# One-hot table lookup moved to the first two field pairs, with its scratch buffers placed inside feat and prod and its steps reordered across the engines

A Trainium2 kernel in raw Bass, reviewed for correctness before it was run.

## The reference

~~~python
import numpy as np
import jax
import jax.numpy as jnp
def _softmax(x, axis=-1):
    return jax.nn.softmax(x, axis=axis)
def _gelu(x):
    return jax.nn.gelu(x, approximate=True)
def _silu(x):
    return jax.nn.silu(x)
def _sigmoid(x):
    return jax.nn.sigmoid(x)
def _layernorm(x, axis=-1, eps=1e-05):
    m = jnp.mean(x, axis=axis, keepdims=True)
    v = jnp.var(x, axis=axis, keepdims=True)
    return (x - m) / jnp.sqrt(v + eps)
def _scatter_add(tgt, idx, src, axis=0):
    return tgt.at[idx].add(src)
def _segment_sum(src, seg, n):
    return jax.ops.segment_sum(src, seg, n)
kernel_name = 'mk_dlrm_tower_d1_rec_r8_a5b8d8'
def setup_inputs(seed: int=0):
    np.random.seed(seed)
    _w = jnp.asarray
    def _rec_inputs():
        import jax
        import jax.numpy as jnp
        _tk = jax.random.key(seed)
        dense_ctx = jax.random.normal(jax.random.fold_in(_tk, 190), (512, 16), jnp.float32)
        ids = jnp.stack([jax.random.randint(jax.random.fold_in(_tk, 200 + f), (512,), 0, v, jnp.int32) for f, v in enumerate([1250, 1250, 1250, 1000, 12500, 12500, 1000, 1250, 125000, 1000, 1000, 1250, 1250, 1000, 12500, 12500, 1000, 12500, 1000, 125000, 12500, 1000, 1000, 12500, 1000, 12500, 12500, 1000, 1250, 12500, 1000, 12500])], axis=1)
        tbl_0 = 0.05 * jax.random.normal(jax.random.fold_in(_tk, 500 + 0), (1250, 64), jnp.float32)
        tbl_1 = 0.05 * jax.random.normal(jax.random.fold_in(_tk, 500 + 1), (1250, 64), jnp.float32)
        tbl_2 = 0.05 * jax.random.normal(jax.random.fold_in(_tk, 500 + 2), (1250, 64), jnp.float32)
        tbl_3 = 0.05 * jax.random.normal(jax.random.fold_in(_tk, 500 + 3), (1000, 64), jnp.float32)
        tbl_4 = 0.05 * jax.random.normal(jax.random.fold_in(_tk, 500 + 4), (12500, 64), jnp.float32)
        tbl_5 = 0.05 * jax.random.normal(jax.random.fold_in(_tk, 500 + 5), (12500, 64), jnp.float32)
        tbl_6 = 0.05 * jax.random.normal(jax.random.fold_in(_tk, 500 + 6), (1000, 64), jnp.float32)
        tbl_7 = 0.05 * jax.random.normal(jax.random.fold_in(_tk, 500 + 7), (1250, 64), jnp.float32)
        tbl_8 = 0.05 * jax.random.normal(jax.random.fold_in(_tk, 500 + 8), (125000, 64), jnp.float32)
        tbl_9 = 0.05 * jax.random.normal(jax.random.fold_in(_tk, 500 + 9), (1000, 64), jnp.float32)
        tbl_10 = 0.05 * jax.random.normal(jax.random.fold_in(_tk, 500 + 10), (1000, 64), jnp.float32)
        tbl_11 = 0.05 * jax.random.normal(jax.random.fold_in(_tk, 500 + 11), (1250, 64), jnp.float32)
        tbl_12 = 0.05 * jax.random.normal(jax.random.fold_in(_tk, 500 + 12), (1250, 64), jnp.float32)
        tbl_13 = 0.05 * jax.random.normal(jax.random.fold_in(_tk, 500 + 13), (1000, 64), jnp.float32)
        tbl_14 = 0.05 * jax.random.normal(jax.random.fold_in(_tk, 500 + 14), (12500, 64), jnp.float32)
        tbl_15 = 0.05 * jax.random.normal(jax.random.fold_in(_tk, 500 + 15), (12500, 64), jnp.float32)
        tbl_16 = 0.05 * jax.random.normal(jax.random.fold_in(_tk, 500 + 16), (1000, 64), jnp.float32)
        tbl_17 = 0.05 * jax.random.normal(jax.random.fold_in(_tk, 500 + 17), (12500, 64), jnp.float32)
        tbl_18 = 0.05 * jax.random.normal(jax.random.fold_in(_tk, 500 + 18), (1000, 64), jnp.float32)
        tbl_19 = 0.05 * jax.random.normal(jax.random.fold_in(_tk, 500 + 19), (125000, 64), jnp.float32)
        tbl_20 = 0.05 * jax.random.normal(jax.random.fold_in(_tk, 500 + 20), (12500, 64), jnp.float32)
        tbl_21 = 0.05 * jax.random.normal(jax.random.fold_in(_tk, 500 + 21), (1000, 64), jnp.float32)
        tbl_22 = 0.05 * jax.random.normal(jax.random.fold_in(_tk, 500 + 22), (1000, 64), jnp.float32)
        tbl_23 = 0.05 * jax.random.normal(jax.random.fold_in(_tk, 500 + 23), (12500, 64), jnp.float32)
        tbl_24 = 0.05 * jax.random.normal(jax.random.fold_in(_tk, 500 + 24), (1000, 64), jnp.float32)
        tbl_25 = 0.05 * jax.random.normal(jax.random.fold_in(_tk, 500 + 25), (12500, 64), jnp.float32)
        tbl_26 = 0.05 * jax.random.normal(jax.random.fold_in(_tk, 500 + 26), (12500, 64), jnp.float32)
        tbl_27 = 0.05 * jax.random.normal(jax.random.fold_in(_tk, 500 + 27), (1000, 64), jnp.float32)
        tbl_28 = 0.05 * jax.random.normal(jax.random.fold_in(_tk, 500 + 28), (1250, 64), jnp.float32)
        tbl_29 = 0.05 * jax.random.normal(jax.random.fold_in(_tk, 500 + 29), (12500, 64), jnp.float32)
        tbl_30 = 0.05 * jax.random.normal(jax.random.fold_in(_tk, 500 + 30), (1000, 64), jnp.float32)
        tbl_31 = 0.05 * jax.random.normal(jax.random.fold_in(_tk, 500 + 31), (12500, 64), jnp.float32)
        _rk = jax.random.fold_in(_tk, 7)
        W_top1 = 0.0441942 * jax.random.normal(jax.random.fold_in(_tk, 801), (512, 512), jnp.float32)
        W_top2 = 0.0441942 * jax.random.normal(jax.random.fold_in(_tk, 802), (512, 256), jnp.float32)
        W_top3 = 0.0625 * jax.random.normal(jax.random.fold_in(_tk, 803), (256, 1), jnp.float32)
        b_top1 = jnp.zeros((512,), jnp.float32)
        b_top2 = jnp.zeros((256,), jnp.float32)
        return (dense_ctx, ids, tbl_0, tbl_1, tbl_2, tbl_3, tbl_4, tbl_5, tbl_6, tbl_7, tbl_8, tbl_9, tbl_10, tbl_11, tbl_12, tbl_13, tbl_14, tbl_15, tbl_16, tbl_17, tbl_18, tbl_19, tbl_20, tbl_21, tbl_22, tbl_23, tbl_24, tbl_25, tbl_26, tbl_27, tbl_28, tbl_29, tbl_30, tbl_31, W_top1, b_top1, W_top2, b_top2, W_top3)
    dense_ctx, ids, tbl_0, tbl_1, tbl_2, tbl_3, tbl_4, tbl_5, tbl_6, tbl_7, tbl_8, tbl_9, tbl_10, tbl_11, tbl_12, tbl_13, tbl_14, tbl_15, tbl_16, tbl_17, tbl_18, tbl_19, tbl_20, tbl_21, tbl_22, tbl_23, tbl_24, tbl_25, tbl_26, tbl_27, tbl_28, tbl_29, tbl_30, tbl_31, W_top1, b_top1, W_top2, b_top2, W_top3 = _rec_inputs()
    def _L0_rec_setup():
        import jax, jax.numpy as jnp
        import numpy as np
        B = 256
        NUM_FIELDS = 32
        EMBED = 64
        P = NUM_FIELDS * (NUM_FIELDS - 1) // 2
        _ROW, _COL = np.triu_indices(NUM_FIELDS, k=1)
        ROW_IDX = jnp.asarray(_ROW, dtype=jnp.int32)
        COL_IDX = jnp.asarray(_COL, dtype=jnp.int32)
        key = jax.random.key(seed)
        k1, k2 = jax.random.split(key)
        emb_inputs = jax.random.normal(k1, (B, NUM_FIELDS, EMBED), dtype=jnp.float32)
        fan_in = P * EMBED
        fan_out = EMBED
        std = float(np.sqrt(2.0 / (fan_in + fan_out)))
        kernel = jax.random.normal(k2, (EMBED, P, EMBED), dtype=jnp.float32) * std
        return {'emb_inputs': emb_inputs, 'kernel': kernel}
    _L0_rec_all = _L0_rec_setup()
    _L0_rec_in = {k: v for k, v in _L0_rec_all.items() if k in ('kernel',)}
    del _L0_rec_all
    return {'dense_ctx': dense_ctx, 'ids': ids, 'tbl_0': tbl_0, 'tbl_1': tbl_1, 'tbl_2': tbl_2, 'tbl_3': tbl_3, 'tbl_4': tbl_4, 'tbl_5': tbl_5, 'tbl_6': tbl_6, 'tbl_7': tbl_7, 'tbl_8': tbl_8, 'tbl_9': tbl_9, 'tbl_10': tbl_10, 'tbl_11': tbl_11, 'tbl_12': tbl_12, 'tbl_13': tbl_13, 'tbl_14': tbl_14, 'tbl_15': tbl_15, 'tbl_16': tbl_16, 'tbl_17': tbl_17, 'tbl_18': tbl_18, 'tbl_19': tbl_19, 'tbl_20': tbl_20, 'tbl_21': tbl_21, 'tbl_22': tbl_22, 'tbl_23': tbl_23, 'tbl_24': tbl_24, 'tbl_25': tbl_25, 'tbl_26': tbl_26, 'tbl_27': tbl_27, 'tbl_28': tbl_28, 'tbl_29': tbl_29, 'tbl_30': tbl_30, 'tbl_31': tbl_31, 'W_top1': W_top1, 'b_top1': b_top1, 'W_top2': W_top2, 'b_top2': b_top2, 'W_top3': W_top3, 'L0_rec_kernel': _L0_rec_in['kernel']}
def reference(dense_ctx, ids, tbl_0, tbl_1, tbl_2, tbl_3, tbl_4, tbl_5, tbl_6, tbl_7, tbl_8, tbl_9, tbl_10, tbl_11, tbl_12, tbl_13, tbl_14, tbl_15, tbl_16, tbl_17, tbl_18, tbl_19, tbl_20, tbl_21, tbl_22, tbl_23, tbl_24, tbl_25, tbl_26, tbl_27, tbl_28, tbl_29, tbl_30, tbl_31, W_top1, b_top1, W_top2, b_top2, W_top3, L0_rec_kernel):
    import jax
    import jax.numpy as jnp
    def _L0_rec_ref(emb_inputs, kernel):
        import jax, jax.numpy as jnp
        import numpy as np
        B = 256
        NUM_FIELDS = 32
        EMBED = 64
        P = NUM_FIELDS * (NUM_FIELDS - 1) // 2
        _ROW, _COL = np.triu_indices(NUM_FIELDS, k=1)
        ROW_IDX = jnp.asarray(_ROW, dtype=jnp.int32)
        COL_IDX = jnp.asarray(_COL, dtype=jnp.int32)
        p = emb_inputs[:, ROW_IDX]
        q = emb_inputs[:, COL_IDX]
        return jnp.einsum('bne,hne,bnh->bn', p, kernel, q)
    e = jnp.stack([tbl_0[ids[:, 0]], tbl_1[ids[:, 1]], tbl_2[ids[:, 2]], tbl_3[ids[:, 3]], tbl_4[ids[:, 4]], tbl_5[ids[:, 5]], tbl_6[ids[:, 6]], tbl_7[ids[:, 7]], tbl_8[ids[:, 8]], tbl_9[ids[:, 9]], tbl_10[ids[:, 10]], tbl_11[ids[:, 11]], tbl_12[ids[:, 12]], tbl_13[ids[:, 13]], tbl_14[ids[:, 14]], tbl_15[ids[:, 15]], tbl_16[ids[:, 16]], tbl_17[ids[:, 17]], tbl_18[ids[:, 18]], tbl_19[ids[:, 19]], tbl_20[ids[:, 20]], tbl_21[ids[:, 21]], tbl_22[ids[:, 22]], tbl_23[ids[:, 23]], tbl_24[ids[:, 24]], tbl_25[ids[:, 25]], tbl_26[ids[:, 26]], tbl_27[ids[:, 27]], tbl_28[ids[:, 28]], tbl_29[ids[:, 29]], tbl_30[ids[:, 30]], tbl_31[ids[:, 31]]], axis=1)
    z = _L0_rec_ref(e, L0_rec_kernel)
    z = z.reshape(z.shape[0], -1)
    h = jnp.concatenate([z, dense_ctx], axis=1)
    h = jnp.maximum(h @ W_top1 + b_top1, 0.0)
    h = jnp.maximum(h @ W_top2 + b_top2, 0.0)
    y = h @ W_top3
    return y
_drawn_inputs = setup_inputs
def setup_inputs(seed=0):
    import zlib
    import numpy as np
    out = dict(_drawn_inputs(seed))
    spreads = {'b_top1': (0.0, 0.1), 'b_top2': (0.0, 0.1)}
    factors = {'tbl_0': 8.0,
     'tbl_1': 8.0,
     'tbl_2': 8.0,
     'tbl_3': 8.0,
     'tbl_4': 8.0,
     'tbl_5': 8.0,
     'tbl_6': 8.0,
     'tbl_7': 8.0,
     'tbl_8': 8.0,
     'tbl_9': 8.0,
     'tbl_10': 8.0,
     'tbl_11': 8.0,
     'tbl_12': 8.0,
     'tbl_13': 8.0,
     'tbl_14': 8.0,
     'tbl_15': 8.0,
     'tbl_16': 8.0,
     'tbl_17': 8.0,
     'tbl_18': 8.0,
     'tbl_19': 8.0,
     'tbl_20': 8.0,
     'tbl_21': 8.0,
     'tbl_22': 8.0,
     'tbl_23': 8.0,
     'tbl_24': 8.0,
     'tbl_25': 8.0,
     'tbl_26': 8.0,
     'tbl_27': 8.0,
     'tbl_28': 8.0,
     'tbl_29': 8.0,
     'tbl_30': 8.0,
     'tbl_31': 8.0,
     'L0_rec_kernel': 8.0}
    for name, (base, spread) in spreads.items():
        noise = np.random.default_rng([zlib.crc32(name.encode()), seed]).standard_normal(out[name].shape)
        drawn = base * np.exp(spread * noise) if base else spread * noise
        out[name] = jnp.asarray(drawn.astype(out[name].dtype))
    for name, factor in factors.items():
        out[name] = (out[name] * factor).astype(out[name].dtype)
    return out
~~~

## The kernel before

This version passed the check below.

~~~python
from contextlib import ExitStack
import numpy as np
import concourse.bass as bass
from concourse import mybir
F32 = mybir.dt.float32
F32R = mybir.dt.float32r
BF16 = mybir.dt.bfloat16
I32 = mybir.dt.int32
I16 = mybir.dt.int16
ALU = mybir.AluOpType
ACT = mybir.ActivationFunctionType
P = 128
FIELDS = 32
EMBED = 64
BATCH = 512
BT = BATCH // P
NK = FIELDS // 2
DENSE = 16
HID1, HID2 = 512, 256
M1, M2 = HID1 // P, HID2 // P
GROUPS = [(k, j) for k in range(NK) for j in range(k + 1)]
GROUP_C = [[2 * k, 2 * k + 1] if j < k else [2 * k + 1] for k, j in GROUPS]
TILES = [(g, i, c, GROUPS[g][1]) for g, cs in enumerate(GROUP_C) for i, c in enumerate(cs)]
FIRST_TILE = [next(t for t, x in enumerate(TILES) if x[0] == g) for g in range(len(GROUPS))]
NT = len(TILES)
GROUP_END = [sum(k + 1 for k in range(n + 1)) for n in range(NK)]
CHUNK = 16
BLOCKS = CHUNK // 2
NQ = NT // CHUNK
CC = BLOCKS * P
ZT = 64
NZ = NT // ZT
BATCH_T = 4
LOOKED_UP = [0, 3]
GATHERED = [k for k in range(NK) if k not in LOOKED_UP]
TP = 125
PARTS = 3
E_SLOTS, X_SLOTS, R_SLOTS, H_SLOTS, S_SLOTS, T_SLOTS, P_SLOTS = 4, 2, 3, 2, 5, 3, 7
O_SLOTS = 6
SUM_LAG = 2
Z_LAG = 2
X_LEAD = 13
def z_row(t, i):
    return t // ZT, 32 * (t % BATCH_T) + 2 * ((t % ZT) // BATCH_T) + i
def tile_fields(t):
    _, _, c, j = TILES[t]
    return [(2 * j, c), (2 * j + 1, c)]
def turn(k):
    return 0 if k == 0 else max((k - 1) ** 2, k * k - X_LEAD)
def split_turn(q):
    return q - 10 if q < 2 else 2 * q - 3 if q < S_SLOTS else CHUNK * (q - S_SLOTS + 1) + 2
def dlrm_tower(nc, dense_z, ids, ids_up, row_ids, tables, k_tiles, w1, w2, w3, b1, b2, out):
    rows = {f: tables[f].shape[0] // TP for k in LOOKED_UP for f in (2 * k, 2 * k + 1)}
    max_rows = max(rows.values())
    assert all(rows[f] * TP == tables[f].shape[0] for f in rows)
    lookups = {k: [(i, r) for r in range(max_rows) for i in range(2) if r < rows[2 * k + i]] for k in LOOKED_UP}
    first_lookup = {k: sum(len(lookups[n]) for n in LOOKED_UP if n < k) for k in LOOKED_UP}
    ctx = ExitStack()
    with ctx:
        def sb(name, shape, dt=F32):
            return ctx.enter_context(nc.sbuf_tensor(name, shape, dt))
        def ps(name, shape):
            return ctx.enter_context(nc.psum_tensor(name, shape, F32))
        def sem(name):
            return ctx.enter_context(nc.semaphore(name))
        ids_sb = sb("ids_sb", [P, BT, FIELDS], I32)
        emb = sb("emb", [P, E_SLOTS, BT, 2 * EMBED])
        table = sb("table", [TP, 2, max_rows * EMBED])
        parts = sb("parts", [TP, PARTS, 2, max_rows * EMBED], BF16)
        one_hot = sb("one_hot", [TP, O_SLOTS, BATCH], BF16)
        ids_short = sb("ids_short", [TP, len(rows), BATCH], I16)
        row_ids_sb = sb("row_ids_sb", [TP, len(rows), max_rows])
        ident = sb("ident", [P, P])
        ones_at = sb("ones_at", [P, 62])
        feat = sb("feat", [P, NK, BATCH])
        feat_hi = sb("feat_hi", [P, X_SLOTS, BATCH], F32R)
        feat_lo = sb("feat_lo", [P, X_SLOTS, BATCH], F32R)
        x_hi = sb("x_hi", [P, X_SLOTS, 2, BATCH], F32R)
        x_lo = sb("x_lo", [P, X_SLOTS, 2, BATCH], F32R)
        k_raw = sb("k_raw", [P, R_SLOTS, CC])
        k_hi = sb("k_hi", [P, H_SLOTS, CC], F32R)
        k_lo = sb("k_lo", [P, H_SLOTS, CC], F32R)
        k_st = sb("k_st", [P, S_SLOTS, 2, CC], F32R)
        prod = sb("prod", [P, P_SLOTS, 2, BATCH])
        z_sb = sb("z_sb", [P, NZ, BATCH])
        w1_sb = sb("w1_sb", [P, NZ, HID1])
        ids_wide = w1_sb[:].bitcast(I32)
        w2_sb = sb("w2_sb", [P, M1, HID2])
        w3_sb = sb("w3_sb", [P, M2])
        b1_sb = sb("b1_sb", [P, M1])
        b2_sb = sb("b2_sb", [P, M2])
        h1_sb = prod[:, 0:2, :, :].rearrange("p a b n -> p (a b) n")
        h2_sb = prod[:, 2, :, :]
        y_sb = sb("y_sb", [1, BATCH])
        t_ps = ps("t_ps", [P, T_SLOTS, 2, BATCH])
        z_ps = ps("z_ps", [P, BATCH])
        f_ps = ps("f_ps", [P, BATCH])
        ids_loaded = sem("ids_loaded")
        consts_made = sem("consts_made")
        zeroed = sem("zeroed")
        ids_wide_loaded = sem("ids_wide_loaded")
        ids_short_made = sem("ids_short_made")
        tables_loaded = sem("tables_loaded")
        part1_made = sem("part1_made")
        rest_made = sem("rest_made")
        part2_made = sem("part2_made")
        part3_made = sem("part3_made")
        one_hot_made = sem("one_hot_made")
        one_hot_used = sem("one_hot_used")
        gathered = [sem(f"gathered{i}") for i in range(E_SLOTS)]
        f_transposed = sem("f_transposed")
        f_copied = sem("f_copied")
        fl_made = sem("fl_made")
        xh_placed = sem("xh_placed")
        xl_placed = [sem(f"xl_placed{i}") for i in range(X_SLOTS)]
        k_loaded = [sem(f"k_loaded{i}") for i in range(R_SLOTS)]
        kh_made = sem("kh_made")
        kh_placed = sem("kh_placed")
        kl_made = sem("kl_made")
        kl_placed = [sem(f"kl_placed{i}") for i in range(S_SLOTS)]
        t_made = sem("t_made")
        p_made = sem("p_made")
        summed = sem("summed")
        z_made = sem("z_made")
        w_loaded = sem("w_loaded")
        h1_summed = sem("h1_summed")
        h1_made = sem("h1_made")
        h2_summed = sem("h2_summed")
        h2_made = sem("h2_made")
        y_summed = sem("y_summed")
        y_made = sem("y_made")
        y_stored = sem("y_stored")
        W_DMAS = 2 * NZ + 4
        def tiles_gone(eng, t):
            if t > 0:
                eng.wait_ge(t_made, TILES[t - 1][0] + 1)
        def x_slot_free(eng, k):
            if k >= X_SLOTS:
                eng.wait_ge(t_made, GROUP_END[k - X_SLOTS])
        block = ctx.enter_context(nc.Block())
        @block.sync
        def _(sp):
            sp.dma_start(ids_sb[:], ids.rearrange("(t p) f -> p t f", p=P)).then_inc(ids_loaded, 16)
            sp.dma_start(ids_wide, ids_up.broadcast_to([P, len(rows), BATCH])).then_inc(ids_wide_loaded, 16)
            sp.dma_start(row_ids_sb[:], row_ids).then_inc(ids_wide_loaded, 16)
            def load_tables(k):
                if k != LOOKED_UP[0]:
                    sp.wait_ge(part3_made, LOOKED_UP.index(k))
                for i in range(2):
                    f = 2 * k + i
                    sp.dma_start(table[:, i, 0:rows[f] * EMBED],
                                 tables[f].rearrange("(p r) e -> p (r e)", p=TP)).then_inc(tables_loaded, 16)
            def load_k(q):
                if q >= R_SLOTS:
                    sp.wait_ge(kl_made, q - R_SLOTS + 1)
                    sp.wait_ge(kh_placed, 2 * (q - R_SLOTS + 1))
                sp.dma_start(k_raw[:, q % R_SLOTS, :], k_tiles[q]).then_inc(k_loaded[q % R_SLOTS], 16)
            def place_k_lo(q):
                sp.wait_ge(kl_made, q + 1)
                tiles_gone(sp, CHUNK * (q - S_SLOTS + 1))
                s, r = q % S_SLOTS, q % H_SLOTS
                for side, to, of in ((0, slice(64, 128), slice(0, 64)), (1, slice(0, 64), slice(64, 128))):
                    sp.dma_start(k_st[to, s, side, :].bitcast(F32),
                                 k_lo[of, r, :].bitcast(F32)).then_inc(kl_placed[s], 16)
            def place_x_lo(k):
                sp.wait_ge(fl_made, k + 1)
                x_slot_free(sp, k)
                s = k % X_SLOTS
                for i in range(2):
                    for to in (slice(0, 64), slice(64, 128)):
                        sp.dma_start(x_lo[to, s, i, :].bitcast(F32),
                                     feat_lo[64 * i:64 * i + 64, s, :].bitcast(F32)).then_inc(xl_placed[s], 16)
            weights = [(to[:, n, :], of[:, n, :]) for n in range(NZ) for to, of in ((z_sb, dense_z), (w1_sb, w1))]
            weights += [(w2_sb[:], w2), (w3_sb[:], w3), (b1_sb[:], b1), (b2_sb[:], b2)]
            def load_weights():
                if len(weights) == 2 * NZ + 4:
                    sp.wait_ge(ids_short_made, len(LOOKED_UP))
                for to, of in weights[:2]:
                    sp.dma_start(to, of).then_inc(w_loaded, 16)
                del weights[:2]
            events = [(turn(k) + (2 if k > 7 else 0), 2, place_x_lo, k) for k in range(NK)]
            events += [(split_turn(q) + 3, 1, place_k_lo, q) for q in range(NQ)]
            events += [(-110 if k == LOOKED_UP[0] else -90, 0, load_tables, k) for k in LOOKED_UP]
            events += [(-100 if q < R_SLOTS else split_turn(q - R_SLOTS) + 4, 0, load_k, q) for q in range(NQ)]
            for _, _, step, n in sorted(events, key=lambda x: (x[0], x[1], x[3])):
                step(n)
                if step is place_x_lo:
                    load_weights()
            sp.wait_ge(y_made, 1)
            sp.dma_start(out.rearrange("b o -> o b"), y_sb[:]).then_inc(y_stored, 16)
            sp.wait_ge(y_stored, 16)
        @block.gpsimd
        def _(pool):
            pool.wait_ge(zeroed, 1)
            nc.gpsimd.affine_select(out=ident[:], in_=ident[:], compare_op=ALU.not_equal, fill=1.0,
                                    base=0, pattern=[[-1, P]], channel_multiplier=1).then_inc(consts_made, 1)
            pool.wait_ge(ids_loaded, 16)
            for n, k in enumerate(GATHERED):
                if n >= E_SLOTS:
                    pool.wait_ge(f_transposed, GATHERED[n - E_SLOTS] + 1)
                for i in range(2):
                    for t in range(BT):
                        f = 2 * k + i
                        pool.indirect_dma_start(
                            emb[:, n % E_SLOTS, t, EMBED * i:EMBED * (i + 1)], None, tables[f],
                            bass.IndirectOffsetOnAxis(ap=ids_sb[:, t, f:f + 1], axis=0),
                        ).then_inc(gathered[n % E_SLOTS], 16)
        @block.scalar
        def _(act):
            def split_x(k):
                s = k % X_SLOTS
                act.wait_ge(f_transposed, k + 1)
                if k >= X_SLOTS:
                    act.wait_ge(fl_made, k - X_SLOTS + 1)
                nc.scalar.activation(feat_hi[:, s, :], f_ps[:], ACT.Copy).then_inc(f_copied, 1)
                nc.scalar.activation(feat[:, k, :], f_ps[:], ACT.Copy).then_inc(f_copied, 1)
                x_slot_free(act, k)
                for i in range(2):
                    for to in (slice(0, 64), slice(64, 128)):
                        nc.scalar.activation(x_hi[to, s, i, :], f_ps[64 * i:64 * i + 64, :],
                                             ACT.Copy).then_inc(xh_placed, 1)
            def split_k(q):
                raw = k_raw[:, q % R_SLOTS, :]
                act.wait_ge(k_loaded[q % R_SLOTS], 16 * (q // R_SLOTS + 1))
                if q >= H_SLOTS:
                    act.wait_ge(kl_made, q - H_SLOTS + 1)
                nc.scalar.activation(k_hi[:, q % H_SLOTS, :], raw, ACT.Copy).then_inc(kh_made, 1)
                tiles_gone(act, CHUNK * (q - S_SLOTS + 1))
                for side, at in ((0, slice(0, 64)), (1, slice(64, 128))):
                    nc.scalar.activation(k_st[at, q % S_SLOTS, side, :], raw[at, :],
                                         ACT.Copy).then_inc(kh_placed, 1)
            def split_tables(k):
                n = LOOKED_UP.index(k)
                act.wait_ge(tables_loaded, 32 * (n + 1))
                if n > 0:
                    act.wait_ge(f_transposed, LOOKED_UP[n - 1] + 1)
                for i in range(2):
                    w = rows[2 * k + i] * EMBED
                    nc.scalar.activation(parts[:, 0, i, 0:w], table[:, i, 0:w], ACT.Copy).then_inc(part1_made, 1)
                for i in range(2):
                    w = rows[2 * k + i] * EMBED
                    act.wait_ge(rest_made, 2 * n + i + 1)
                    nc.scalar.activation(parts[:, 1, i, 0:w], table[:, i, 0:w], ACT.Copy).then_inc(part2_made, 1)
            events = [(turn(k), 1, split_x, k) for k in range(NK)]
            events += [(-20 if k == LOOKED_UP[0] else 0, 2, split_tables, k) for k in LOOKED_UP]
            events += [(split_turn(q), 0, split_k, q) for q in range(NQ)]
            for _, _, step, n in sorted(events, key=lambda x: (x[0], x[1], x[3])):
                step(n)
            act.wait_ge(w_loaded, 16 * W_DMAS)
            for m in range(0, M1, 2):
                act.wait_ge(h1_summed, m + 1)
                nc.scalar.activation(h1_sb[:, m, :], t_ps[:, m // 2, m % 2, :], ACT.Relu,
                                     bias=b1_sb[:, m:m + 1]).then_inc(h1_made, 1)
            act.wait_ge(h2_summed, 1)
            nc.scalar.activation(h2_sb[:, 0, :], t_ps[:, 2, 0, :], ACT.Relu,
                                 bias=b2_sb[:, 0:1]).then_inc(h2_made, 1)
            act.wait_ge(y_summed, 1)
            nc.scalar.activation(y_sb[:], f_ps[0:1, :], ACT.Copy).then_inc(y_made, 1)
        @block.vector
        def _(dve):
            nc.vector.memset(ident[:], 0.0).then_inc(zeroed, 1)
            nc.vector.memset(ones_at[:], 0.0).then_inc(zeroed, 1)
            dve.wait_ge(zeroed, 2)
            nc.vector.memset(ones_at[0:64, 30:31], 1.0).then_inc(consts_made, 1)
            nc.vector.memset(ones_at[64:128, 31:32], 1.0).then_inc(consts_made, 1)
            def rest_of_x(k):
                s = k % X_SLOTS
                dve.wait_ge(f_copied, 2 * (k + 1))
                if k >= X_SLOTS:
                    dve.wait_ge(xl_placed[s], 64 * (k // X_SLOTS))
                nc.vector.tensor_tensor(feat_lo[:, s, :], feat[:, k, :], feat_hi[:, s, :].bitcast(F32),
                                        ALU.subtract).then_inc(fl_made, 1)
            def rest_of_k(q):
                s = q % H_SLOTS
                dve.wait_ge(kh_made, q + 1)
                if q >= H_SLOTS:
                    n = q - H_SLOTS
                    dve.wait_ge(kl_placed[n % S_SLOTS], 32 * (n // S_SLOTS + 1))
                nc.vector.tensor_tensor(k_lo[:, s, :], k_raw[:, q % R_SLOTS, :], k_hi[:, s, :].bitcast(F32),
                                        ALU.subtract).then_inc(kl_made, 1)
            def make_one_hot(k, count):
                for n in range(first_lookup[k], first_lookup[k] + len(lookups[k]))[count]:
                    i, r = lookups[k][n - first_lookup[k]]
                    at = 2 * LOOKED_UP.index(k) + i
                    if n >= O_SLOTS:
                        dve.wait_ge(one_hot_used, n - O_SLOTS + 1)
                    nc.vector.tensor_scalar(one_hot[:, n % O_SLOTS, :], ids_short[:, at, :],
                                            row_ids_sb[:, at, r:r + 1], None,
                                            ALU.is_equal).then_inc(one_hot_made, 1)
            def begin_lookup(k):
                n = LOOKED_UP.index(k)
                dve.wait_ge(ids_wide_loaded, 32)
                nc.vector.tensor_copy(ids_short[:, 2 * n:2 * n + 2, :],
                                      ids_wide[0:TP, 2 * n:2 * n + 2, :]).then_inc(ids_short_made, 1)
                for i in range(2):
                    w = rows[2 * k + i] * EMBED
                    dve.wait_ge(part1_made, 2 * n + i + 1)
                    nc.vector.tensor_tensor(table[:, i, 0:w], table[:, i, 0:w], parts[:, 0, i, 0:w],
                                            ALU.subtract).then_inc(rest_made, 1)
                dve.wait_ge(ids_short_made, n + 1)
                make_one_hot(k, slice(0, 4))
                for i in range(2):
                    w = rows[2 * k + i] * EMBED
                    dve.wait_ge(part2_made, 2 * n + i + 1)
                    last = nc.vector.tensor_tensor(parts[:, 2, i, 0:w], table[:, i, 0:w], parts[:, 1, i, 0:w],
                                                   ALU.subtract)
                last.then_inc(part3_made, 1)
                make_one_hot(k, slice(4, O_SLOTS))
            def end_lookup(k):
                make_one_hot(k, slice(O_SLOTS, None))
            def make_z(n):
                dve.wait_ge(summed, ZT // BATCH_T * (n + 1))
                if n == 0:
                    dve.wait_ge(w_loaded, 16 * W_DMAS)
                nc.vector.tensor_tensor(z_sb[:, n, :], z_ps[:], z_sb[:, n, :],
                                        ALU.add).then_inc(z_made, 1)
            events = [(turn(k) + (2 if k > 7 else 0), 1, rest_of_x, k) for k in range(NK)]
            events += [(split_turn(q) + 2, 0, rest_of_k, q) for q in range(NQ)]
            events += [(ZT * (n + 1) + 4, 2, make_z, n) for n in range(NZ)]
            for k in LOOKED_UP:
                events.append((-20 if k == LOOKED_UP[0] else 0, 2, begin_lookup, k))
                events.append((-19 if k == LOOKED_UP[0] else turn(k), 0, end_lookup, k))
            events.sort(key=lambda x: (x[0], x[1], x[3]))
            for g, (k, j) in enumerate(GROUPS):
                while events and events[0][0] <= FIRST_TILE[g]:
                    _, _, step, n = events.pop(0)
                    step(n)
                dve.wait_ge(t_made, g + 1)
                if g >= P_SLOTS:
                    last = FIRST_TILE[g - P_SLOTS + 1] - 1
                    dve.wait_ge(summed, last // BATCH_T + 1)
                n = len(GROUP_C[g])
                nc.vector.tensor_tensor(
                    prod[:, g % P_SLOTS, 0:n, :], t_ps[:, g % T_SLOTS, 0:n, :],
                    feat[:, j:j + 1, :].broadcast_to([P, n, BATCH]), ALU.mult).then_inc(p_made, 1)
            for _, _, step, n in events:
                step(n)
            for m in range(1, M1, 2):
                dve.wait_ge(h1_summed, m + 1)
                nc.vector.tensor_scalar(h1_sb[:, m, :], t_ps[:, m // 2, m % 2, :], b1_sb[:, m:m + 1], 0.0,
                                        ALU.add, ALU.max).then_inc(h1_made, 1)
            dve.wait_ge(h2_summed, 2)
            nc.vector.tensor_scalar(h2_sb[:, 1, :], t_ps[:, 2, 1, :], b2_sb[:, 1:2], 0.0,
                                    ALU.add, ALU.max).then_inc(h2_made, 1)
        @block.tensor
        def _(pe):
            def look_up_fields(k):
                pe.wait_ge(part3_made, LOOKED_UP.index(k) + 1)
                if k > 0:
                    pe.wait_ge(xh_placed, 4 * k)
                done = first_lookup[k]
                for r in range(max_rows):
                    pair = [i for i, row in lookups[k] if row == r]
                    pe.wait_ge(one_hot_made, done + len(pair))
                    for part in range(PARTS):
                        for at, i in enumerate(pair):
                            last = nc.tensor.matmul(
                                f_ps[EMBED * i:EMBED * (i + 1), :], parts[:, part, i, EMBED * r:EMBED * (r + 1)],
                                one_hot[:, (done + at) % O_SLOTS, :], start=(r == 0 and part == 0),
                                stop=(r == rows[2 * k + i] - 1 and part == PARTS - 1),
                                tile_position=(0, EMBED * i))
                            if part == PARTS - 1:
                                last.then_inc(one_hot_used, 1)
                    done += len(pair)
                pe.wait_ge(one_hot_used, done)
                pe.sem_inc(f_transposed, 1)
            def transpose_fields(k):
                n = GATHERED.index(k)
                if n == 0:
                    pe.wait_ge(consts_made, 3)
                pe.wait_ge(gathered[n % E_SLOTS], 128 * (n // E_SLOTS + 1))
                if k > 0:
                    pe.wait_ge(xh_placed, 4 * k)
                for t in range(BT):
                    last = nc.tensor.transpose(f_ps[:, P * t:P * (t + 1)], emb[:, n % E_SLOTS, t, :],
                                               ident[:])
                last.then_inc(f_transposed, 1)
            def contract(g):
                k, j = GROUPS[g]
                if j == 0:
                    pe.wait_ge(xh_placed, 4 * (k + 1))
                    pe.wait_ge(xl_placed[k % X_SLOTS], 64 * (k // X_SLOTS + 1))
                if g >= T_SLOTS:
                    pe.wait_ge(p_made, g - T_SLOTS + 1)
                for i, c in enumerate(GROUP_C[g]):
                    t = FIRST_TILE[g] + i
                    q = t // CHUNK
                    if t % CHUNK == 0:
                        pe.wait_ge(kh_placed, 2 * (q + 1))
                        pe.wait_ge(kl_placed[q % S_SLOTS], 32 * (q // S_SLOTS + 1))
                    b = t % CHUNK // 2
                    weights = k_st[:, q % S_SLOTS, t % 2, P * b:P * (b + 1)]
                    nc.tensor.matmul(t_ps[:, g % T_SLOTS, i, :], weights, x_hi[:, k % X_SLOTS, c % 2, :],
                                     start=True, stop=False)
                    last = nc.tensor.matmul(t_ps[:, g % T_SLOTS, i, :], weights, x_lo[:, k % X_SLOTS, c % 2, :],
                                            start=False, stop=True)
                last.then_inc(t_made, 1)
            def sum_batch(m):
                t0 = BATCH_T * m
                n, at = t0 // ZT, t0 % ZT // BATCH_T
                pe.wait_ge(p_made, TILES[t0 + BATCH_T - 1][0] + 1)
                if at == 0 and n > 0:
                    pe.wait_ge(z_made, n)
                for t in range(t0, t0 + BATCH_T):
                    g, i, _, _ = TILES[t]
                    a = 32 * (t % BATCH_T)
                    last = nc.tensor.matmul(z_ps[a:a + 32, :], ones_at[:, 30 - 2 * at:62 - 2 * at],
                                            prod[:, g % P_SLOTS, i, :], start=(at == 0),
                                            stop=(at == ZT // BATCH_T - 1), tile_position=(0, a))
                last.then_inc(summed, 1)
            turns = [(turn(k), k) for k in range(NK)]
            m = 0
            for g in range(len(GROUPS)):
                while turns and turns[0][0] <= FIRST_TILE[g]:
                    k = turns.pop(0)[1]
                    (look_up_fields if k in LOOKED_UP else transpose_fields)(k)
                contract(g)
                while m < NT // BATCH_T and (TILES[BATCH_T * (m + 1) - 1][0]
                                             <= g - SUM_LAG - Z_LAG * (m * BATCH_T % ZT == 0)):
                    sum_batch(m)
                    m += 1
            while BATCH_T * m < NT:
                sum_batch(m)
                m += 1
            pe.wait_ge(w_loaded, 16 * W_DMAS)
            pe.wait_ge(p_made, len(GROUPS))
            for n in range(NZ):
                pe.wait_ge(z_made, n + 1)
                for i in range(M1):
                    last = nc.tensor.matmul(t_ps[:, i // 2, i % 2, :], w1_sb[:, n, P * i:P * (i + 1)],
                                            z_sb[:, n, :], start=(n == 0), stop=(n == NZ - 1))
                    if n == NZ - 1:
                        last.then_inc(h1_summed, 1)
            pe.wait_ge(h1_made, M1)
            for m in range(M2):
                for i in range(M1):
                    last = nc.tensor.matmul(t_ps[:, 2, m, :], w2_sb[:, i, P * m:P * (m + 1)], h1_sb[:, i, :],
                                            start=(i == 0), stop=(i == M1 - 1))
                last.then_inc(h2_summed, 1)
            pe.wait_ge(h2_made, M2)
            for m in range(M2):
                last = nc.tensor.matmul(f_ps[0:1, :], w3_sb[:, m:m + 1], h2_sb[:, m, :],
                                        start=(m == 0), stop=(m == M2 - 1))
            last.then_inc(y_summed, 1)
def kernel(**inputs):
    import concourse.bacc as bacc
    from concourse.bass_utils import run_bass_kernel_spmd
    pair_at = {rc: n for n, rc in enumerate(zip(*np.triu_indices(FIELDS, k=1)))}
    k_in = np.asarray(inputs["L0_rec_kernel"])
    w1_in = np.asarray(inputs["W_top1"])
    dense_in = np.asarray(inputs["dense_ctx"])
    n_pairs = k_in.shape[1]
    k_tiles = np.zeros((NQ, 2, EMBED, BLOCKS, 2, EMBED), k_in.dtype)
    w1 = np.zeros((P, NZ, HID1), w1_in.dtype)
    dense_z = np.zeros((P, NZ, BATCH), dense_in.dtype)
    free = 0
    for t in range(NT):
        for i, rc in enumerate(tile_fields(t)):
            n, row = z_row(t, i)
            if rc in pair_at:
                k_tiles[t // CHUNK, t % 2, :, t % CHUNK // 2, i, :] = k_in[:, pair_at[rc], :]
                w1[row, n] = w1_in[pair_at[rc]]
            else:
                w1[row, n] = w1_in[n_pairs + free]
                dense_z[row, n] = dense_in[:, free]
                free += 1
    looked_up = [2 * k + i for k in LOOKED_UP for i in range(2)]
    rows = [inputs[f"tbl_{f}"].shape[0] // TP for f in looked_up]
    row_ids = np.zeros((TP, len(rows), max(rows)), np.float32)
    for n, r in enumerate(rows):
        row_ids[:, n, :r] = np.arange(TP * r).reshape(TP, r)
    arrays = {
        "dense_z": dense_z,
        "ids": np.ascontiguousarray(inputs["ids"]),
        "ids_up": np.ascontiguousarray(np.asarray(inputs["ids"])[:, looked_up].T)[None],
        "row_ids": row_ids,
        **{f"tbl_{f}": np.ascontiguousarray(inputs[f"tbl_{f}"]) for f in range(FIELDS)},
        "k_tiles": k_tiles.reshape(NQ, P, CC),
        "w1": w1,
        "w2": np.ascontiguousarray(np.asarray(inputs["W_top2"]).reshape(M1, P, HID2).transpose(1, 0, 2)),
        "w3": np.ascontiguousarray(np.asarray(inputs["W_top3"]).reshape(M2, P).T),
        "b1": np.ascontiguousarray(np.asarray(inputs["b_top1"]).reshape(M1, P).T),
        "b2": np.ascontiguousarray(np.asarray(inputs["b_top2"]).reshape(M2, P).T),
    }
    nc = bacc.Bacc("TRN2", target_bir_lowering=False, num_devices=1)
    ap = {n: nc.dram_tensor(n, a.shape, mybir.dt.from_np(a.dtype), kind="ExternalInput").ap()
          for n, a in arrays.items()}
    y = nc.dram_tensor("y", (BATCH, 1), F32, kind="ExternalOutput").ap()
    dlrm_tower(nc, ap["dense_z"], ap["ids"], ap["ids_up"], ap["row_ids"], [ap[f"tbl_{f}"] for f in range(FIELDS)], ap["k_tiles"],
               ap["w1"], ap["w2"], ap["w3"], ap["b1"], ap["b2"], y)
    return run_bass_kernel_spmd(nc, [arrays], core_ids=[0]).results[0]["y"]
~~~

## The change

The change looks up field pairs 0 and 1 by one-hot matmul, so that the first two feature tiles do not wait for indirect gathers. Both pairs of tables are loaded and split into three bf16 parts at the start. The raw tables and the one-hot rows live in parts of `prod` and `feat` that are not yet in use. This removes the one-hot ring and its semaphore and pays for an eighth product slot. The matmuls now run part by part, so the tensor engine can begin once the first part exists.

~~~diff
--- before.py
+++ after.py
@@ -30,14 +30,13 @@
 CC = BLOCKS * P
 ZT = 64
 NZ = NT // ZT
 BATCH_T = 4
-LOOKED_UP = [0, 3]
+LOOKED_UP = [0, 1]
 GATHERED = [k for k in range(NK) if k not in LOOKED_UP]
 TP = 125
 PARTS = 3
-E_SLOTS, X_SLOTS, R_SLOTS, H_SLOTS, S_SLOTS, T_SLOTS, P_SLOTS = 4, 2, 3, 2, 5, 3, 7
-O_SLOTS = 6
+E_SLOTS, X_SLOTS, R_SLOTS, H_SLOTS, S_SLOTS, T_SLOTS, P_SLOTS = 4, 2, 3, 2, 5, 3, 8
 SUM_LAG = 2
 Z_LAG = 2
 X_LEAD = 13
 def z_row(t, i):
@@ -64,11 +63,9 @@
         def sem(name):
             return ctx.enter_context(nc.semaphore(name))
         ids_sb = sb("ids_sb", [P, BT, FIELDS], I32)
         emb = sb("emb", [P, E_SLOTS, BT, 2 * EMBED])
-        table = sb("table", [TP, 2, max_rows * EMBED])
-        parts = sb("parts", [TP, PARTS, 2, max_rows * EMBED], BF16)
-        one_hot = sb("one_hot", [TP, O_SLOTS, BATCH], BF16)
+        parts = [sb(f"parts{n}", [TP, PARTS, 2, max_rows * EMBED], BF16) for n in range(len(LOOKED_UP))]
         ids_short = sb("ids_short", [TP, len(rows), BATCH], I16)
         row_ids_sb = sb("row_ids_sb", [TP, len(rows), max_rows])
         ident = sb("ident", [P, P])
         ones_at = sb("ones_at", [P, 62])
@@ -81,8 +78,12 @@
         k_hi = sb("k_hi", [P, H_SLOTS, CC], F32R)
         k_lo = sb("k_lo", [P, H_SLOTS, CC], F32R)
         k_st = sb("k_st", [P, S_SLOTS, 2, CC], F32R)
         prod = sb("prod", [P, P_SLOTS, 2, BATCH])
+        table = prod[0:TP, P_SLOTS - 3:P_SLOTS, :, :].rearrange("p a b n -> p (a b n)")[
+            :, 0:len(rows) * max_rows * EMBED].rearrange("p (n i w) -> p n i w", i=2, w=max_rows * EMBED)
+        one_hot = [feat[0:TP, NK - max_rows:NK, :].bitcast(BF16).rearrange("p a (b n) -> p (a b) n", b=2),
+                   prod[0:TP, 0:max_rows // 2, :, :].bitcast(BF16).rearrange("p a c (b n) -> p (a c b) n", b=2)]
         z_sb = sb("z_sb", [P, NZ, BATCH])
         w1_sb = sb("w1_sb", [P, NZ, HID1])
         ids_wide = w1_sb[:].bitcast(I32)
         w2_sb = sb("w2_sb", [P, M1, HID2])
@@ -105,9 +106,8 @@
         rest_made = sem("rest_made")
         part2_made = sem("part2_made")
         part3_made = sem("part3_made")
         one_hot_made = sem("one_hot_made")
-        one_hot_used = sem("one_hot_used")
         gathered = [sem(f"gathered{i}") for i in range(E_SLOTS)]
         f_transposed = sem("f_transposed")
         f_copied = sem("f_copied")
         fl_made = sem("fl_made")
@@ -143,13 +143,11 @@
             sp.dma_start(ids_sb[:], ids.rearrange("(t p) f -> p t f", p=P)).then_inc(ids_loaded, 16)
             sp.dma_start(ids_wide, ids_up.broadcast_to([P, len(rows), BATCH])).then_inc(ids_wide_loaded, 16)
             sp.dma_start(row_ids_sb[:], row_ids).then_inc(ids_wide_loaded, 16)
             def load_tables(k):
-                if k != LOOKED_UP[0]:
-                    sp.wait_ge(part3_made, LOOKED_UP.index(k))
                 for i in range(2):
                     f = 2 * k + i
-                    sp.dma_start(table[:, i, 0:rows[f] * EMBED],
+                    sp.dma_start(table[:, LOOKED_UP.index(k), i, 0:rows[f] * EMBED],
                                  tables[f].rearrange("(p r) e -> p (r e)", p=TP)).then_inc(tables_loaded, 16)
             def load_k(q):
                 if q >= R_SLOTS:
                     sp.wait_ge(kl_made, q - R_SLOTS + 1)
@@ -179,9 +177,9 @@
                     sp.dma_start(to, of).then_inc(w_loaded, 16)
                 del weights[:2]
             events = [(turn(k) + (2 if k > 7 else 0), 2, place_x_lo, k) for k in range(NK)]
             events += [(split_turn(q) + 3, 1, place_k_lo, q) for q in range(NQ)]
-            events += [(-110 if k == LOOKED_UP[0] else -90, 0, load_tables, k) for k in LOOKED_UP]
+            events += [(-110, 0, load_tables, k) for k in LOOKED_UP]
             events += [(-100 if q < R_SLOTS else split_turn(q - R_SLOTS) + 4, 0, load_k, q) for q in range(NQ)]
             for _, _, step, n in sorted(events, key=lambda x: (x[0], x[1], x[3])):
                 step(n)
                 if step is place_x_lo:
@@ -231,19 +229,17 @@
                                          ACT.Copy).then_inc(kh_placed, 1)
             def split_tables(k):
                 n = LOOKED_UP.index(k)
                 act.wait_ge(tables_loaded, 32 * (n + 1))
-                if n > 0:
-                    act.wait_ge(f_transposed, LOOKED_UP[n - 1] + 1)
                 for i in range(2):
                     w = rows[2 * k + i] * EMBED
-                    nc.scalar.activation(parts[:, 0, i, 0:w], table[:, i, 0:w], ACT.Copy).then_inc(part1_made, 1)
+                    nc.scalar.activation(parts[n][:, 0, i, 0:w], table[:, n, i, 0:w], ACT.Copy).then_inc(part1_made, 1)
                 for i in range(2):
                     w = rows[2 * k + i] * EMBED
                     act.wait_ge(rest_made, 2 * n + i + 1)
-                    nc.scalar.activation(parts[:, 1, i, 0:w], table[:, i, 0:w], ACT.Copy).then_inc(part2_made, 1)
+                    nc.scalar.activation(parts[n][:, 1, i, 0:w], table[:, n, i, 0:w], ACT.Copy).then_inc(part2_made, 1)
             events = [(turn(k), 1, split_x, k) for k in range(NK)]
-            events += [(-20 if k == LOOKED_UP[0] else 0, 2, split_tables, k) for k in LOOKED_UP]
+            events += [(-20, 0, split_tables, k) for k in LOOKED_UP]
             events += [(split_turn(q), 0, split_k, q) for q in range(NQ)]
             for _, _, step, n in sorted(events, key=lambda x: (x[0], x[1], x[3])):
                 step(n)
             act.wait_ge(w_loaded, 16 * W_DMAS)
@@ -278,14 +274,12 @@
                     dve.wait_ge(kl_placed[n % S_SLOTS], 32 * (n // S_SLOTS + 1))
                 nc.vector.tensor_tensor(k_lo[:, s, :], k_raw[:, q % R_SLOTS, :], k_hi[:, s, :].bitcast(F32),
                                         ALU.subtract).then_inc(kl_made, 1)
             def make_one_hot(k, count):
-                for n in range(first_lookup[k], first_lookup[k] + len(lookups[k]))[count]:
-                    i, r = lookups[k][n - first_lookup[k]]
+                for n in range(len(lookups[k]))[count]:
+                    i, r = lookups[k][n]
                     at = 2 * LOOKED_UP.index(k) + i
-                    if n >= O_SLOTS:
-                        dve.wait_ge(one_hot_used, n - O_SLOTS + 1)
-                    nc.vector.tensor_scalar(one_hot[:, n % O_SLOTS, :], ids_short[:, at, :],
+                    nc.vector.tensor_scalar(one_hot[LOOKED_UP.index(k)][:, n, :], ids_short[:, at, :],
                                             row_ids_sb[:, at, r:r + 1], None,
                                             ALU.is_equal).then_inc(one_hot_made, 1)
             def begin_lookup(k):
                 n = LOOKED_UP.index(k)
@@ -294,21 +288,19 @@
                                       ids_wide[0:TP, 2 * n:2 * n + 2, :]).then_inc(ids_short_made, 1)
                 for i in range(2):
                     w = rows[2 * k + i] * EMBED
                     dve.wait_ge(part1_made, 2 * n + i + 1)
-                    nc.vector.tensor_tensor(table[:, i, 0:w], table[:, i, 0:w], parts[:, 0, i, 0:w],
+                    nc.vector.tensor_tensor(table[:, n, i, 0:w], table[:, n, i, 0:w], parts[n][:, 0, i, 0:w],
                                             ALU.subtract).then_inc(rest_made, 1)
                 dve.wait_ge(ids_short_made, n + 1)
-                make_one_hot(k, slice(0, 4))
+                make_one_hot(k, slice(0, 6))
                 for i in range(2):
                     w = rows[2 * k + i] * EMBED
                     dve.wait_ge(part2_made, 2 * n + i + 1)
-                    last = nc.vector.tensor_tensor(parts[:, 2, i, 0:w], table[:, i, 0:w], parts[:, 1, i, 0:w],
+                    last = nc.vector.tensor_tensor(parts[n][:, 2, i, 0:w], table[:, n, i, 0:w], parts[n][:, 1, i, 0:w],
                                                    ALU.subtract)
-                last.then_inc(part3_made, 1)
-                make_one_hot(k, slice(4, O_SLOTS))
-            def end_lookup(k):
-                make_one_hot(k, slice(O_SLOTS, None))
+                    last.then_inc(part3_made, 1)
+                make_one_hot(k, slice(6, None))
             def make_z(n):
                 dve.wait_ge(summed, ZT // BATCH_T * (n + 1))
                 if n == 0:
                     dve.wait_ge(w_loaded, 16 * W_DMAS)
@@ -317,10 +309,9 @@
             events = [(turn(k) + (2 if k > 7 else 0), 1, rest_of_x, k) for k in range(NK)]
             events += [(split_turn(q) + 2, 0, rest_of_k, q) for q in range(NQ)]
             events += [(ZT * (n + 1) + 4, 2, make_z, n) for n in range(NZ)]
             for k in LOOKED_UP:
-                events.append((-20 if k == LOOKED_UP[0] else 0, 2, begin_lookup, k))
-                events.append((-19 if k == LOOKED_UP[0] else turn(k), 0, end_lookup, k))
+                events.append((-20 if k == LOOKED_UP[0] else 0, 0, begin_lookup, k))
             events.sort(key=lambda x: (x[0], x[1], x[3]))
             for g, (k, j) in enumerate(GROUPS):
                 while events and events[0][0] <= FIRST_TILE[g]:
                     _, _, step, n = events.pop(0)
@@ -344,27 +335,22 @@
                                     ALU.add, ALU.max).then_inc(h2_made, 1)
         @block.tensor
         def _(pe):
             def look_up_fields(k):
-                pe.wait_ge(part3_made, LOOKED_UP.index(k) + 1)
+                n = LOOKED_UP.index(k)
                 if k > 0:
                     pe.wait_ge(xh_placed, 4 * k)
-                done = first_lookup[k]
-                for r in range(max_rows):
-                    pair = [i for i, row in lookups[k] if row == r]
-                    pe.wait_ge(one_hot_made, done + len(pair))
-                    for part in range(PARTS):
-                        for at, i in enumerate(pair):
-                            last = nc.tensor.matmul(
-                                f_ps[EMBED * i:EMBED * (i + 1), :], parts[:, part, i, EMBED * r:EMBED * (r + 1)],
-                                one_hot[:, (done + at) % O_SLOTS, :], start=(r == 0 and part == 0),
-                                stop=(r == rows[2 * k + i] - 1 and part == PARTS - 1),
-                                tile_position=(0, EMBED * i))
-                            if part == PARTS - 1:
-                                last.then_inc(one_hot_used, 1)
-                    done += len(pair)
-                pe.wait_ge(one_hot_used, done)
-                pe.sem_inc(f_transposed, 1)
+                for part, made in enumerate((part1_made, part2_made, part3_made)):
+                    pe.wait_ge(made, 2 * (n + 1))
+                    for at, (i, r) in enumerate(lookups[k]):
+                        if part == 0:
+                            pe.wait_ge(one_hot_made, first_lookup[k] + at + 1)
+                        last = nc.tensor.matmul(
+                            f_ps[EMBED * i:EMBED * (i + 1), :], parts[n][:, part, i, EMBED * r:EMBED * (r + 1)],
+                            one_hot[n][:, at, :], start=(r == 0 and part == 0),
+                            stop=(r == rows[2 * k + i] - 1 and part == PARTS - 1),
+                            tile_position=(0, EMBED * i))
+                last.then_inc(f_transposed, 1)
             def transpose_fields(k):
                 n = GATHERED.index(k)
                 if n == 0:
                     pe.wait_ge(consts_made, 3)
~~~

## The check

The check is the build for the chip, then a run in the instruction-level simulator with its race detector on. The run must end, and the outputs must be finite and agree with the reference within bounds. The ways it can end:

A. it passes
B. a data race: two accesses to the same memory (SBUF, PSUM or DRAM) that nothing orders, a PSUM bank conflict among them
C. a semaphore race: a wait that different increments can meet, or an increment or clear that is not ordered with a wait and can change what the wait sees
D. deadlock or hang: instructions wait on each other for ever, whether the build finds the cycle, the simulator stops, or the run times out
E. NaN or inf turns up in an output or on the way
F. wrong values: finite, but they differ from the reference by more than the check allows
G. a read of memory that was never written or still holds another tile's data, or an access out of bounds
H. the build refuses the kernel: no space, an operand or instruction that the hardware rules do not allow, or a check of the builder such as low-precision accumulation
I. the chip stops the program with an error

## The review, before the run

**Sizes and views.** Fields 0 to 3 have 1250, 1250, 1250 and 1000 rows, so `rows` is 10, 10, 10, 8 and `max_rows` is 10.
- `table` needs 4·640 = 2560 of the 3072 floats in `prod` slots 5 to 7.
- `one_hot[0]` has 20 rows in `feat[6:16]` for 20 lookups. `one_hot[1]` has 20 rows in `prod` slots 0 to 4 for 18 lookups. The two `prod` views do not overlap.
- SBUF grows by about 512 bytes, to roughly 211.4 kB per partition. That is below the usable space of about 208 KiB.
- The float32-to-bf16 `bitcast` doubles the last dimension, and the later merges are contiguous. A small build risk remains.

**Reuse of the borrowed memory.**
- `feat[6..15]` is written only by `split_x(k)` with k ≥ 6, behind `f_transposed`, so after lookup 0.
- `prod` is first overwritten after `t_made`, which follows both lookups on the tensor engine. The scalar engine's last table reads are covered through `part2_made`.
- Safe.

**PSUM.** The two halves of `f_ps` are in different quadrants. Each half has one `start` (r = 0, part 0) and one `stop`. A single increment on the last matmul suffices, as `sum_batch` already relies on for four column tiles.

**Counts.** `part1_made`, `part2_made` and `part3_made` each gain 2 per pair, against waits of `2 * (n + 1)`. `one_hot_made` gains 20 + 18, against `first_lookup[k] + at + 1`. These match.

**`tables_loaded`.** The removed line `sp.wait_ge(part3_made, LOOKED_UP.index(k))` was what kept the second pair's loads behind the first pair's consumers.
- Both `load_tables` calls now sit at turn -110, so sync issues four DMAs back to back, each adding 16 to the one semaphore.
- The scalar engine still does `act.wait_ge(tables_loaded, 32 * (n + 1))`. For n = 0 that is 32 out of a possible 64.
- Any mix of increments from the four DMAs can meet it. Loads 3 and 4 could satisfy it before `table[:, 0, ...]` has landed.
- The Trainium skill's page "DMA: Bandwidth & Descriptors" says completion is not FIFO per issuing engine and asks for one semaphore per in-flight slot.
- The rest of the file follows that rule: `k_loaded`, `xl_placed`, `kl_placed` and `gathered` are arrays, and `w_loaded` and `ids_wide_loaded` are waited for at their totals. Only this wait is ambiguous.

**Engine order.**
- Scalar events: both `split_tables` are at -20, `split_k(0)` at -10, `split_k(1)` at -9.
- Vector events: `begin_lookup(0)` at -20, `rest_of_k(0)` at -8, `rest_of_k(1)` at -7, `begin_lookup(1)` at 0.
- In `split_tables(1)` the scalar engine reaches `act.wait_ge(rest_made, 2 * n + i + 1)`, which is 3. `begin_lookup(0)` supplies only 2; the third comes from `begin_lookup(1)`.
- Before that, the vector engine stands in `rest_of_k(0)` at `dve.wait_ge(kh_made, q + 1)`, which is 1. That increment comes from `split_k(0)`, which the scalar engine issues only after `split_tables(1)`.
- This is a closed cycle. The tensor engine is then stuck in `look_up_fields(1)` at `xh_placed >= 4`.

**Which shows first.** The scalar engine reaches the blocked `rest_made` wait only after passing `tables_loaded >= 64`, so all four loads have landed by then. The unordered increments on `tables_loaded` therefore occur before everything stops. A detector that works during the run reports the semaphore first. If it treats one queue as ordered, or reports only at the end, the deadlock is what appears. Passing is not plausible.

**Numerics.** The three-part bf16 split and the exact one-hot are unchanged. Only the summation order differs.

The place of least trust is the `tables_loaded` wait in `split_tables`, followed by the event key `-20` for the second `split_tables`.

A 1%, B 4%, C 53%, D 37%, E 0%, F 1%, G 1%, H 3%, I 0%

Forecast: C.

## The result

The version failed with a semaphore race.

~~~text
SemaphoreRace: Activation (I-626) waits for semaphore $105 tables_loaded >= 32, which can be met by SP (I-55) (incremented it to 16), SP (I-56) (incremented it to 32) and also by SP (I-57) (incremented it to 48), SP (I-58) (incremented it to 64): on hardware the wait may pass after either.
~~~

## The repair

A later version passed the same check. Against the failing version:

~~~diff
--- before.py
+++ after.py
@@ -47,7 +47,7 @@
 def turn(k):
     return 0 if k == 0 else max((k - 1) ** 2, k * k - X_LEAD)
 def split_turn(q):
-    return q - 10 if q < 2 else 2 * q - 3 if q < S_SLOTS else CHUNK * (q - S_SLOTS + 1) + 2
+    return 7 * q - 16 if q < 2 else 2 * q - 3 if q < S_SLOTS else CHUNK * (q - S_SLOTS + 1) + 2
 def dlrm_tower(nc, dense_z, ids, ids_up, row_ids, tables, k_tiles, w1, w2, w3, b1, b2, out):
     rows = {f: tables[f].shape[0] // TP for k in LOOKED_UP for f in (2 * k, 2 * k + 1)}
     max_rows = max(rows.values())
@@ -101,7 +101,7 @@
         zeroed = sem("zeroed")
         ids_wide_loaded = sem("ids_wide_loaded")
         ids_short_made = sem("ids_short_made")
-        tables_loaded = sem("tables_loaded")
+        tables_loaded = [sem(f"tables_loaded{i}") for i in range(len(LOOKED_UP))]
         part1_made = sem("part1_made")
         rest_made = sem("rest_made")
         part2_made = sem("part2_made")
@@ -147,7 +147,7 @@
                 for i in range(2):
                     f = 2 * k + i
                     sp.dma_start(table[:, LOOKED_UP.index(k), i, 0:rows[f] * EMBED],
-                                 tables[f].rearrange("(p r) e -> p (r e)", p=TP)).then_inc(tables_loaded, 16)
+                                 tables[f].rearrange("(p r) e -> p (r e)", p=TP)).then_inc(tables_loaded[LOOKED_UP.index(k)], 16)
             def load_k(q):
                 if q >= R_SLOTS:
                     sp.wait_ge(kl_made, q - R_SLOTS + 1)
@@ -229,7 +229,7 @@
                                          ACT.Copy).then_inc(kh_placed, 1)
             def split_tables(k):
                 n = LOOKED_UP.index(k)
-                act.wait_ge(tables_loaded, 32 * (n + 1))
+                act.wait_ge(tables_loaded[n], 32)
                 for i in range(2):
                     w = rows[2 * k + i] * EMBED
                     nc.scalar.activation(parts[n][:, 0, i, 0:w], table[:, n, i, 0:w], ACT.Copy).then_inc(part1_made, 1)
@@ -238,7 +238,7 @@
                     act.wait_ge(rest_made, 2 * n + i + 1)
                     nc.scalar.activation(parts[n][:, 1, i, 0:w], table[:, n, i, 0:w], ACT.Copy).then_inc(part2_made, 1)
             events = [(turn(k), 1, split_x, k) for k in range(NK)]
-            events += [(-20, 0, split_tables, k) for k in LOOKED_UP]
+            events += [(8 * n - 20, 0, split_tables, k) for n, k in enumerate(LOOKED_UP)]
             events += [(split_turn(q), 0, split_k, q) for q in range(NQ)]
             for _, _, step, n in sorted(events, key=lambda x: (x[0], x[1], x[3])):
                 step(n)
@@ -281,7 +281,7 @@
                     nc.vector.tensor_scalar(one_hot[LOOKED_UP.index(k)][:, n, :], ids_short[:, at, :],
                                             row_ids_sb[:, at, r:r + 1], None,
                                             ALU.is_equal).then_inc(one_hot_made, 1)
-            def begin_lookup(k):
+            def look_up(k):
                 n = LOOKED_UP.index(k)
                 dve.wait_ge(ids_wide_loaded, 32)
                 nc.vector.tensor_copy(ids_short[:, 2 * n:2 * n + 2, :],
@@ -309,8 +309,7 @@
             events = [(turn(k) + (2 if k > 7 else 0), 1, rest_of_x, k) for k in range(NK)]
             events += [(split_turn(q) + 2, 0, rest_of_k, q) for q in range(NQ)]
             events += [(ZT * (n + 1) + 4, 2, make_z, n) for n in range(NZ)]
-            for k in LOOKED_UP:
-                events.append((-20 if k == LOOKED_UP[0] else 0, 0, begin_lookup, k))
+            events += [(8 * n - 20, 0, look_up, k) for n, k in enumerate(LOOKED_UP)]
             events.sort(key=lambda x: (x[0], x[1], x[3]))
             for g, (k, j) in enumerate(GROUPS):
                 while events and events[0][0] <= FIRST_TILE[g]:
~~~

## Which parts matter

Each of these was run through the same check:

- only the part of the repair at lines 50 to 50 (from `return q - 10 if q < 2 else 2 * q - 3 if q < S_SLOTS else CHUNK * (q -`) of the failing version: failed with a semaphore race, as before
- only the part of the repair at lines 241 to 241 (from `events += [(-20, 0, split_tables, k) for k in LOOKED_UP]`) of the failing version: failed with a semaphore race, as before
- only the part of the repair at lines 284 to 313 (from `def begin_lookup(k):`) of the failing version: failed with a semaphore race, as before
- the repair without its part at lines 50 to 50 (from `return q - 10 if q < 2 else 2 * q - 3 if q < S_SLOTS else CHUNK * (q -`) of the failing version: passed the check
- the repair without its part at lines 241 to 241 (from `events += [(-20, 0, split_tables, k) for k in LOOKED_UP]`) of the failing version: deadlocked ("DeadlockException: Deadlock detected! / simulate(): machine quiescent with 29 timeline(s) still parked — deadlock: /   core 0 I-1538: parked on SemWait { wait: SyncWait { sync_type: semaphore, id: 119, ant_name: Some("xh_placed"), wait_mode: sem_ge_imm, wait_value: Some(4), wait_reg: None }, receive_overhead_ns: 12 }")
- the repair without its part at lines 284 to 313 (from `def begin_lookup(k):`) of the failing version: deadlocked ("DeadlockException: Deadlock detected! / simulate(): machine quiescent with 29 timeline(s) still parked — deadlock: /   core 0 I-1538: parked on SemWait { wait: SyncWait { sync_type: semaphore, id: 119, ant_name: Some("xh_placed"), wait_mode: sem_ge_imm, wait_value: Some(4), wait_reg: None }, receive_overhead_ns: 12 }")

## Why

**The fault.** All four table loads increment one semaphore: `.then_inc(tables_loaded, 16)`. The scalar engine waits for it with `act.wait_ge(tables_loaded, 32 * (n + 1))`. For the first pair (n = 0) that is 32.

In the passing version the second pair's loads stood behind `sp.wait_ge(part3_made, LOOKED_UP.index(k))`. The first pair raises `part3_made` only after the scalar engine has passed its wait for 32, so only two loads could meet that wait. The change deletes this line and gives both `load_tables` calls the key -110.

Sync then issues four DMAs with nothing between them. In program order they raise the count to 16, 32, 48 and 64. These are I-55 to I-58 in the message; I-55 and I-56 load the first pair, I-57 and I-58 the second. The value 32 can be reached by increments from any of the four, which is what the tool says of I-626. The second pair's wait, 64, is the full total and is not ambiguous.

**What removes it.** The repair makes `tables_loaded` a list with one semaphore per pair. Each pair's two loads increment their own entry, and the wait becomes `act.wait_ge(tables_loaded[n], 32)`. Thirty-two is now the whole count, so the wait passes only when both loads of that pair have landed. This is a cure. The semaphore lines alone were not run. Each other part alone left the race, and every run shown with the semaphore lines got past it.

**The schedule lines.** They do not touch this race, but a second fault lies behind it in the failing version. The code order is:
- Scalar: `split_tables(0)`, `split_tables(1)` (both -20), `split_k(0)` (-10).
- Vector: `begin_lookup(0)` (-20), `rest_of_k(0)` (-8), `rest_of_k(1)` (-7), `begin_lookup(1)` (0).

`split_tables(1)` waits for `rest_made` of 3, which `begin_lookup(1)` supplies. Before that step the vector engine stands in `rest_of_k(0)`, waiting for `kh_made` of 1. That comes from `split_k(0)`, which follows `split_tables(1)` on the scalar engine.

Two runs of the partial repair deadlocked with a wait on `xh_placed` of 4 parked. This fits the tensor engine in `look_up_fields(1)`, behind the stopped scalar engine.
- Without the part at 284 to 313: scalar runs `split_tables(1)` (-12) before `split_k(1)` (-9), and vector runs `rest_of_k(1)` (-7) before `begin_lookup(1)` (0). `rest_of_k(1)` needs `split_k(1)`.
- Without line 241: scalar runs `split_tables(1)` (-20) before `split_k(0)` (-16), and vector runs `rest_of_k(0)` (-14) before `look_up(1)` (-12). `rest_of_k(0)` needs `split_k(0)`.

In the second case the new `split_turn` at line 50 is what puts `rest_of_k(0)` ahead of `look_up(1)`. With the old `split_turn` it would sit at -8, after `look_up(1)`. By the keys, the semaphore lines plus 284 to 313 would also leave no such cycle; this was not run.

Line 50 is needed for neither fault: the repair without it passed. The rename to `look_up` has no effect.

**Not settled.** The failing version with only its semaphores repaired was not run, so its deadlock rests on the event keys. Whether the checker reported the race while the program was still running or afterwards is not shown either.

## On a chip

Yes. The Trainium skill's page "DMA: Bandwidth & Descriptors" says DMA completion is not FIFO per issuing engine, and that loads in flight on one semaphore have let a wait pass over stale data. If the instruction carries 125 as the slowest dimension, that page's rule gives 5 engines and 11 immediate increments per load, so three issued loads already give 33 and the wait for 32 could pass before any table has landed. By the code's event order the program would also hang later; no chip run is shown.

## The review in hindsight

The review was right in letter and cause. The deciding step was to ask what the deleted `sp.wait_ge(part3_made, LOOKED_UP.index(k))` had been holding back. It then compared the wait with the total in flight: "For n = 0 that is 32 out of a possible 64." It also set this wait against the file's other DMA semaphores and found it the only ambiguous wait.

It found the closed cycle behind the race as well, and the two deadlocked partial repairs support that reading. Its argument for which shows first was that the blocked `rest_made` wait comes only after `tables_loaded >= 64`. The reported race agrees, though the run does not show when the detector speaks.

The places it called safe (views, borrowed memory, PSUM halves, the other counts) are unchanged in the repaired version, which passed. No real flaw.

## What to carry to other kernels

When a change deletes a wait so that loads can be issued earlier, list every DMA that can now be in flight on each semaphore and compare each wait with the count the semaphore reaches once all of them have landed. A wait below that count may be met by the wrong loads; a semaphore per group of loads is one cure. Then order the steps of each engine by their new keys and follow every cross-engine wait to its producer, because here, by the event keys, a deadlock lay behind the reported race, and two of the three repairs run without part of the reordering hung.
